# A change to a kernel

A Trainium2 kernel in Tile. Each change is traced through the code before it is run; then its result is given, and at the end why.

## The inputs

From the reference program:

~~~python
kernel_name = 'mk_xattn_ffn_d2_seqx_r4_788ec7'
~~~

The reference program's inputs, by name, type and shape:

~~~text
x: float32 [32, 128, 512]
ctx_2048: float32 [32, 128, 512]
L0_xattn_w: float32 [512]
L0_xattn_u: float32 [512]
L0_ffn_Wa: float32 [512, 1536]
L0_ffn_Wp: float32 [512, 512]
L0_ffn_w_std: float32 [16]
L0_ffn_w_rec: float32 [16]
L1_xattn_Wi: float32 [1536, 16]
L1_xattn_bi: float32 [16]
L1_xattn_Wf: float32 [1536, 16]
L1_xattn_bf: float32 [16]
L1_xattn_ln_scale: float32 [512]
L1_ffn_gate_w: float32 [512, 32]
L1_ffn_w_gate: float32 [32, 512, 192]
L1_ffn_w_up: float32 [32, 512, 192]
L1_ffn_w_down: float32 [32, 192, 512]
~~~

## The kernel

This version passes the check below. Parts that the changes do not touch are left out, as marked.

~~~python
import math
from contextlib import ExitStack
import concourse.bass as bass
import concourse.tile as tile
from concourse import mybir
from concourse.bass import IndirectOffsetOnAxis
from concourse.masks import make_identity
from concourse._compat import with_exitstack
F32 = mybir.dt.float32
U32 = mybir.dt.uint32
AF = mybir.ActivationFunctionType
ALU = mybir.AluOpType
AX = mybir.AxisListType
PSUM = bass.MemoryType.PSUM
DRAM = bass.MemoryType.DRAM
P = 128
B, T, C = 32, 128, 512
NC = C // P
GB = 4
NG = B // GB
GT = GB * T
NTOK = B * T
NT = NTOK // P
T1 = T + 1
H, D, DS, R = 16, 32, 24, 8
NHG = H // 4
E, K, INTER = 32, 8, 192
CAP = 2 * (NTOK * K // E)
BLK = 256
NBLK = (NTOK * K + E * (BLK - 1)) // BLK
HALVES = NBLK * 2
DUMP = NBLK * BLK
LOW = -1.0e38
MASKED = -3.0e38
OFF = float(1 << 20)
def flat(ap):
    return ap.rearrange("p b t -> p (b t)")
@with_exitstack
def xattn_ffn_kernel(ctx: ExitStack, tc: tile.TileContext, x, ctx_tok, ctx_ch, w0, u0, Wa, Wp, w_std, w_rec,
                     Wi, bi, Wf, bf, ln_scale, gate_w, w_up_gate, w_rest, out, dbg=None):
    nc = tc.nc
    SCALE = 1.0 / math.sqrt(D)
    dram = ctx.enter_context(tc.tile_pool(name="dram", bufs=1, space=DRAM))
    xn_d = dram.tile([NTOK, C], F32, name="xn_d")
    x3_d = dram.tile([NTOK, C], F32, name="x3_d")
    y_d = dram.tile([DUMP + 1, C], F32, name="y_d")
    tbl_d = [dram.tile([E * CAP, 1], F32, name=f"tbl_d{k}") for k in range(K)]
    const = ctx.enter_context(tc.tile_pool(name="const", bufs=1))
    ident = const.tile([P, P], F32, name="ident")
    make_identity(nc, ident)
    iota_e = const.tile([P, E], F32, name="iota_e")
    nc.gpsimd.iota(iota_e, [[1, E]], base=0, channel_multiplier=0, allow_small_or_imprecise_dtypes=True)
    pid = const.tile([P, 1], F32, name="pid")
    nc.gpsimd.iota(pid, [[0, 1]], base=0, channel_multiplier=1, allow_small_or_imprecise_dtypes=True)
    tokid = const.tile([P, NT], F32, name="tokid")
    nc.gpsimd.iota(tokid, [[P, NT]], base=0, channel_multiplier=1, allow_small_or_imprecise_dtypes=True)
    e_all = const.tile([P, NT, K], F32, name="e_all")
    rk_all = const.tile([P, NT, K], F32, name="rk_all")
    wk_all = const.tile([P, NT, K], F32, name="wk_all")
    cnt = const.tile([P, E], F32, name="cnt")
    zeros = const.tile([P, C], F32, name="zeros")
    nc.vector.memset(zeros, 0.0)
    for k in range(K):
        nc.sync.dma_start(tbl_d[k].rearrange("(p c) o -> p (c o)", p=P), zeros[:, : E * CAP // P])
    nc.sync.dma_start(y_d[DUMP : DUMP + 1, :], zeros[0:1, :])
    token_stages(tc, x, ctx_tok, ctx_ch, w0, u0, Wa, Wp, w_std, w_rec, Wi, bi, Wf, bf, ln_scale, gate_w,
                 xn_d, x3_d, tbl_d, ident, iota_e, tokid, e_all, rk_all, wk_all, cnt, SCALE, dbg)
    small = ctx.enter_context(tc.tile_pool(name="routes", bufs=1))
    ids = small.tile([P, HALVES], U32, name="ids")
    w_rows = small.tile([P, NBLK], U32, name="w_rows")
    r_rows = small.tile([P, NBLK], U32, name="r_rows")
    slots = small.tile([P, NT, K], U32, name="slots")
    routes(tc, tbl_d, iota_e, pid, e_all, rk_all, cnt, ids, w_rows, r_rows, slots)
    experts(tc, xn_d, y_d, w_up_gate, w_rest, ident, ids, w_rows, r_rows)
    combine(tc, x3_d, y_d, wk_all, slots, out)
@with_exitstack
def token_stages(ctx, tc, x, ctx_tok, ctx_ch, w0, u0, Wa, Wp, w_std, w_rec, Wi, bi, Wf, bf, ln_scale, gate_w,
                 xn_d, x3_d, tbl_d, ident, iota_e, tokid, e_all, rk_all, wk_all, cnt, SCALE, dbg):
    nc = tc.nc
    wpool = ctx.enter_context(tc.tile_pool(name="weights", bufs=1))
    mask_q = wpool.tile([P, P], F32, name="mask_q")
    nc.gpsimd.memset(mask_q, 0.0)
    nc.gpsimd.affine_select(out=mask_q, in_=mask_q, compare_op=ALU.is_ge, fill=MASKED, base=0,
                            pattern=[[-1, P]], channel_multiplier=1)
    mask_k = wpool.tile([P, P], F32, name="mask_k")
    nc.gpsimd.memset(mask_k, 0.0)
    nc.gpsimd.affine_select(out=mask_k, in_=mask_k, compare_op=ALU.is_ge, fill=MASKED, base=0,
                            pattern=[[1, P]], channel_multiplier=-1)
    before = wpool.tile([P, P], F32, name="before")
# ... lines 90 to 92 left out
    ones = wpool.tile([P, P], F32, name="ones")
    nc.gpsimd.memset(ones, 1.0)
    nident = wpool.tile([H, H], F32, name="nident")
    nc.vector.tensor_scalar(nident, ident[:H, :H], -1.0, None, ALU.mult)
    mhalf = wpool.tile([P, H], F32, name="mhalf")
    nc.gpsimd.memset(mhalf, -0.5)
    half = wpool.tile([P, H], F32, name="half")
    nc.gpsimd.memset(half, 0.5)
    keep = wpool.tile([H, GB, T], F32, name="keep")
    nc.gpsimd.memset(keep, 1.0)
    nc.gpsimd.memset(keep[:, :, 0:1], 0.0)
    drop = wpool.tile([H, GB, T], F32, name="drop")
    nc.gpsimd.memset(drop, 0.0)
    nc.gpsimd.memset(drop[:, :, 0:1], LOW)
    w_col = wpool.tile([P, NC], F32, name="w_col")
    nc.sync.dma_start(w_col, w0)
    u_col = wpool.tile([P, NC], F32, name="u_col")
    nc.sync.dma_start(u_col, u0)
    gap = wpool.tile([P, GB, T1], F32, name="gap")
    nc.gpsimd.memset(gap, 0.0)
    nc.gpsimd.memset(gap[:, :, 0:1], LOW)
    wp = wpool.tile([P, NC, C], F32, name="wp")
    nc.scalar.dma_start(wp, Wp.rearrange("(c p) n -> p c n", p=P))
    lns = wpool.tile([P, C], F32, name="lns")
    nc.scalar.dma_start(lns, ln_scale.partition_broadcast(P))
    gw = wpool.tile([P, NC, E], F32, name="gw")
    nc.scalar.dma_start(gw, gate_w.rearrange("(c p) e -> p c e", p=P))
    bi_col = wpool.tile([H, 1], F32, name="bi_col")
    nc.scalar.dma_start(bi_col, bi)
    bf_col = wpool.tile([48, 1], F32, name="bf_col")
    nc.scalar.dma_start(bf_col[32:48, :], bf)
    wq = wpool.tile([P, NC, H, D], F32, name="wq")
    wk = wpool.tile([P, NC, H, D], F32, name="wk")
    wv = wpool.tile([P, NC, C], F32, name="wv")
    wif = wpool.tile([P, 2 * NC, 48], F32, name="wif")
    with tc.tile_pool(name="prep", bufs=1) as prep:
        raw = prep.tile([P, NC, 3 * C], F32, name="raw")
        nc.scalar.dma_start(raw, Wa.rearrange("(c p) n -> p c n", p=P))
        s_std = prep.tile([P, H], F32, name="s_std")
        nc.scalar.dma_start(s_std, w_std.partition_broadcast(P))
        s_rec = prep.tile([P, H], F32, name="s_rec")
        nc.scalar.dma_start(s_rec, w_rec.partition_broadcast(P))
        swap = prep.tile([P, H], F32, name="swap")
        nc.vector.tensor_scalar(swap, s_rec, 0.1, None, ALU.is_gt)
        stay = prep.tile([P, H], F32, name="stay")
# ... lines 138 to 142 left out
        low = prep.tile([P, 2, H, R], F32, name="low")
        part = prep.tile([P, H, R], F32, name="part")
# ... lines 145 to 159 left out
        for i, w in enumerate((Wi, Wf)):
            rw = prep.tile([P, 3 * NC, H], F32, name=f"rw{i}")
# ... lines 162 to 164 left out
    xp = ctx.enter_context(tc.tile_pool(name="xp", bufs=2))
    ctp = ctx.enter_context(tc.tile_pool(name="ctp", bufs=1))
    cchp = ctx.enter_context(tc.tile_pool(name="cchp", bufs=2))
    xnp = ctx.enter_context(tc.tile_pool(name="xnp", bufs=2))
    xtp = ctx.enter_context(tc.tile_pool(name="xtp", bufs=2))
    kpp = ctx.enter_context(tc.tile_pool(name="kpp", bufs=1))
    wkp = ctx.enter_context(tc.tile_pool(name="wkp", bufs=2))
    qkvp = ctx.enter_context(tc.tile_pool(name="qkvp", bufs=1))
    atp = ctx.enter_context(tc.tile_pool(name="atp", bufs=2))
    gtp = ctx.enter_context(tc.tile_pool(name="gtp", bufs=1))
    sp = ctx.enter_context(tc.tile_pool(name="sp", bufs=2))
    ps_t = ctx.enter_context(tc.tile_pool(name="ps_t", bufs=2, space=PSUM))
    ps_m = ctx.enter_context(tc.tile_pool(name="ps_m", bufs=2, space=PSUM))
    ps_s = ctx.enter_context(tc.tile_pool(name="ps_s", bufs=3, space=PSUM))
    ps_a = ctx.enter_context(tc.tile_pool(name="ps_a", bufs=1, space=PSUM))
    def rstd_of(var, eps, n, name):
        r = sp.tile([P, n], F32, tag=f"rstd{n}", name=name)
        nc.vector.tensor_scalar(r, var, eps, None, ALU.add)
        nc.gpsimd.tensor_tensor(r, r, mhalf[:, :n], ALU.pow)
        return r
    def layernorm(xt, eps=1e-5):
        mv = sp.tile([P, GB, 2], F32, tag="mv", name="mv")
        for b in range(GB):
            st = sp.tile([P, 6], F32, tag="st", name="st")
            nc.vector.bn_stats(st, xt[:, b, :])
            nc.vector.bn_aggr(mv[:, b, :], st)
        rstd = rstd_of(mv[:, :, 1], eps, GB, "rstd")
        for b in range(GB):
            xn = xnp.tile([P, C], F32, tag="xn", name="xn")
            nc.vector.tensor_scalar(xn, xt[:, b, :], mv[:, b, 0:1], rstd[:, b : b + 1], ALU.subtract, ALU.mult)
            yield b, xn
    def transposed(src_of, n=NC):
        pt = ps_t.tile([P, n, P], F32, tag="tp", name="pt")
        for c in range(n):
            nc.tensor.transpose(pt[:, c, :], src_of(c), ident)
        return pt
    def normed_t(xt, each=None):
        xnT = xtp.tile([P, NC, GT], F32, tag="xnT", name="xnT")
        for b, xn in layernorm(xt):
            if each is not None:
                each(b, xn)
            pt = transposed(lambda c: xn[:, c * P : (c + 1) * P])
            nc.scalar.copy(xnT[:, :, b * T : (b + 1) * T], pt)
        return xnT
    def wkv(xt, vT):
        kp = kpp.tile([P, NC, GB, T1], F32, tag="kp", name="kp")
        nc.gpsimd.memset(kp[:, :, :, 0:1], LOW)
        for b, xn in layernorm(xt):
            pt = transposed(lambda c: xn[:, c * P : (c + 1) * P])
            nc.scalar.copy(kp[:, :, b, 1:], pt)
        for c in range(NC):
            k, v = kp[:, c], vT[:, c]
            kb, vb = k[:, :, 1:], v[:, :, 1:]
            u, w = u_col[:, c : c + 1], w_col[:, c : c + 1]
            decay = wkp.tile([P, GB, T1], F32, tag="wk", name="decay", bufs=7)
            nc.vector.tensor_scalar(decay, gap, w, None, ALU.add)
            o = wkp.tile([P, GB, T1], F32, tag="o", name="o")
            nc.vector.tensor_tensor_scan(flat(o), flat(decay), flat(k), 0.0, ALU.add, ALU.max)
            ob, oa = o[:, :, 0:T], o[:, :, 1:]
            no = wkp.tile([P, GB, T], F32, tag="wk", name="no", bufs=7)
            nc.vector.scalar_tensor_tensor(no, kb, u, ob, ALU.add, ALU.max)
            ae = wkp.tile([P, 2, GB, T], F32, tag="ae", name="ae")
            nc.gpsimd.tensor_tensor(ae[:, 0], ob, no, ALU.subtract)
            nc.vector.scalar_tensor_tensor(ae[:, 1], kb, u, no, ALU.add, ALU.subtract)
            aef = ae.rearrange("p a b t -> p (a b t)")
            nc.scalar.activation(aef, aef, AF.Exp)
            de = wkp.tile([P, 2, GB, T1], F32, tag="de", name="de")
            nc.gpsimd.memset(de[:, :, :, 0:1], LOW)
            nc.vector.scalar_tensor_tensor(de[:, 0, :, 1:], ob, w, oa, ALU.add, ALU.subtract)
            nc.gpsimd.tensor_tensor(de[:, 1, :, 1:], kb, oa, ALU.subtract)
            def_ = de.rearrange("p a b t -> p (a b t)")
            nc.scalar.activation(def_, def_, AF.Exp)
            ev = wkp.tile([P, GB, T1], F32, tag="wk", name="ev", bufs=7)
            nc.gpsimd.tensor_tensor(flat(ev), flat(de[:, 1]), flat(v), ALU.mult)
            p = wkp.tile([P, GB, T1], F32, tag="wk", name="p", bufs=7)
            nc.vector.tensor_tensor_scan(flat(p), flat(de[:, 0]), flat(ev), 0.0, ALU.mult, ALU.add)
            q = wkp.tile([P, GB, T1], F32, tag="wk", name="q", bufs=7)
            nc.vector.tensor_tensor_scan(flat(q), flat(de[:, 0]), flat(de[:, 1]), 0.0, ALU.mult, ALU.add)
            y = wkp.tile([P, GB, T], F32, tag="wk", name="y", bufs=7)
            nc.gpsimd.tensor_tensor(y, ae[:, 1], vb, ALU.mult)
            nc.vector.tensor_tensor(p[:, :, 0:T], p[:, :, 0:T], ae[:, 0], ALU.mult)
            nc.gpsimd.tensor_tensor(y, y, p[:, :, 0:T], ALU.add)
            nc.vector.tensor_tensor(q[:, :, 0:T], q[:, :, 0:T], ae[:, 0], ALU.mult)
            den = ae[:, 1]
            nc.gpsimd.tensor_tensor(den, den, q[:, :, 0:T], ALU.add)
            nc.vector.reciprocal(ae[:, 0], den)
            nc.vector.tensor_tensor(y, y, ae[:, 0], ALU.mult)
            pt = transposed(lambda b: y[:, b, :], GB)
            xs = xt[:, :, c * P : (c + 1) * P]
            nc.vector.tensor_tensor(xs, xs, pt, ALU.add)
    def attention(xt):
        xnT = normed_t(xt)
        qT = qkvp.tile([P, NHG, GT], F32, tag="qT", name="qT")
        kT = qkvp.tile([P, NHG, GT], F32, tag="kT", name="kT")
        for m in range(NHG):
            for w, to in ((wq, qT), (wk, kT)):
                pm = ps_m.tile([P, GT], F32, tag="mm", name="pm")
                for c in range(NC):
                    nc.tensor.matmul(pm, w[:, c, 4 * m : 4 * m + 4, :].rearrange("p h d -> p (h d)"), xnT[:, c, :],
                                     start=c == 0, stop=c == NC - 1)
                nc.any.tensor_copy(to[:, m, :], pm)
        v = qkvp.tile([P, GB, C], F32, tag="v", name="v")
        for b in range(GB):
            pm = ps_m.tile([P, C], F32, tag="mm", name="pm")
            for c in range(NC):
                nc.tensor.matmul(pm, xnT[:, c, b * T : (b + 1) * T], wv[:, c, :], start=c == 0, stop=c == NC - 1)
            nc.any.tensor_copy(v[:, b, :], pm)
        for b in range(GB):
            bs = slice(b * T, (b + 1) * T)
            py = ps_a.tile([P, H, D], F32, tag="acc", name="py")
            total = sp.tile([P, H], F32, tag="total", name="total")
            for j in range(4):
                js = slice(32 * j, 32 * j + 32)
                pa = ps_s.tile([P, NHG, T], F32, tag="sc", name="pa")
                for m in range(NHG):
                    nc.tensor.matmul(pa[:, m, :], qT[js, m, bs], kT[js, m, bs], start=True, stop=True)
                s = atp.tile([P, 4, T], F32, tag="at", name="s", bufs=8)
                nc.vector.scalar_tensor_tensor(s, pa, SCALE, mask_q.unsqueeze(1).to_broadcast([P, 4, T]), ALU.mult, ALU.add)
                top = sp.tile([P, 4], F32, tag="top", name="top", bufs=4)
                nc.vector.tensor_reduce(top, s, AX.X, ALU.max, negate=True)
                for m in range(NHG):
                    nc.scalar.activation(s[:, m, :], s[:, m, :], AF.Exp, bias=top[:, m : m + 1],
                                         accum_out=total[:, 4 * m + j : 4 * m + j + 1])
                pt = transposed(lambda m: s[:, m, :], NHG)
                eT = atp.tile([P, 4, T], F32, tag="at", name="eT", bufs=8)
                nc.any.tensor_copy(eT, pt)
                for m in range(NHG):
                    h = 4 * m + j
                    nc.tensor.matmul(py[:, h, :], eT[:, m, :], v[:, b, h * D : (h + 1) * D], start=True, stop=True)
            inv = sp.tile([P, H], F32, tag="inv", name="inv")
            nc.vector.reciprocal(inv, total)
            y = atp.tile([P, H, D], F32, tag="at", name="y", bufs=8)
            nc.vector.tensor_tensor(y, py, inv.unsqueeze(2).to_broadcast([P, H, D]), ALU.mult)
            yf = y.rearrange("p h d -> p (h d)")
            pt = transposed(lambda c: yf[:, c * P : (c + 1) * P])
            yT = atp.tile([P, NC, T], F32, tag="at", name="yT", bufs=8)
            nc.scalar.copy(yT, pt)
            pm = ps_m.tile([P, C], F32, tag="mm", name="pm")
            for c in range(NC):
                nc.tensor.matmul(pm, yT[:, c, :], wp[:, c, :], start=c == 0, stop=c == NC - 1)
            nc.vector.tensor_tensor(xt[:, b, :], xt[:, b, :], pm, ALU.add)
    def mlstm(xt, ct, cT):
        qT = normed_t(xt)
        pg = ps_m.tile([P, GB, T], F32, tag="mm", name="pg")
        for c in range(2 * NC):
            rhs = qT[:, c, :].rearrange("p (b t) -> p b t", b=GB) if c < NC else cT[:, c - NC, :, 1:]
            nc.tensor.matmul(pg[:48], wif[:, c, :], rhs, start=c == 0, stop=c == 2 * NC - 1)
        za = gtp.tile([48, GB, T], F32, tag="za", name="za")
        lt = gtp.tile([48, GB, T], F32, tag="lt", name="lt")
        z, a, l, top = za, za[:H], lt, lt[:H]
        nc.vector.tensor_scalar(z[32:48], pg[32:48], bf_col[32:48], None, ALU.add)
        nc.vector.scalar_tensor_tensor(l[32:48], z[32:48], -1.0, z[32:48], ALU.mult, ALU.max)
        nc.scalar.activation(l[32:48], l[32:48], AF.Exp, scale=-1.0)
        nc.scalar.activation(l[32:48], l[32:48], AF.Ln, bias=1.0)
        f = gtp.tile([H, GB, T], F32, tag="f", name="f")
# ... lines 320 to 324 left out
        pt = ps_t.tile([P, GB, 2, H], F32, tag="tp", name="ptg")
        for b in range(GB):
            nc.tensor.transpose(pt[:, b, 0, :], a[:, b, :], ident[:H, :H])
            nc.tensor.transpose(pt[:, b, 1, :], f[:, b, :], ident[:H, :H])
        aT = sp.tile([P, GB, H], F32, tag="aT", name="aT")
        nc.vector.tensor_copy(aT, pt[:, :, 0, :])
        least = sp.tile([P, GB, H], F32, tag="least", name="least")
        nc.scalar.activation(least, pt[:, :, 1, :], AF.Exp, scale=-1.0)
        for b in range(GB):
            bs = slice(b * T, (b + 1) * T)
            hs = atp.tile([P, H, D + 1], F32, tag="hs", name="hs")
            for j in range(4):
                js = slice(32 * j, 32 * j + 32)
                pb = ps_s.tile([P, NHG, T], F32, tag="sc", name="pb")
                for m in range(NHG):
                    h = 4 * m + j
                    nc.tensor.matmul(pb[:, m, :], nident[:, h : h + 1].to_broadcast([H, P]), top[:, b, :],
                                     start=True, stop=True)
                d = atp.tile([P, NHG, T], F32, tag="at", name="d", bufs=8)
                nc.vector.tensor_tensor(d, pb, mask_k.unsqueeze(1).to_broadcast([P, NHG, T]), ALU.add)
                for m in range(NHG):
                    h = 4 * m + j
                    nc.scalar.activation(d[:, m, :], d[:, m, :], AF.Exp, bias=aT[:, b, h : h + 1])
                pa = ps_s.tile([P, NHG, T], F32, tag="sc", name="pa")
                for m in range(NHG):
                    nc.tensor.matmul(pa[:, m, :], cT[js, m, b, 1:], qT[js, m, bs], start=True, stop=True)
                ctd = atp.tile([P, NHG, T], F32, tag="at", name="ctd", bufs=8)
                nc.vector.scalar_tensor_tensor(ctd, pa, SCALE, d, ALU.mult, ALU.mult)
                if j % 2 == 0:
                    ph = ps_a.tile([P, 2, NHG, D + 1], F32, tag="acc", name="ph")
                for m in range(NHG):
                    h = 4 * m + j
                    nc.tensor.matmul(ph[:, j % 2, m, :], ctd[:, m, :], ct[:, b, h * (D + 1) : (h + 1) * (D + 1)],
                                     start=True, stop=True)
                if j % 2 == 1:
                    nc.any.tensor_copy(hs.rearrange("p (m j) d -> p j m d", j=4)[:, j - 1 : j + 1], ph)
            n = sp.tile([P, H], F32, tag="n", name="n")
            nc.vector.scalar_tensor_tensor(n, hs[:, :, D], -1.0, hs[:, :, D], ALU.mult, ALU.max)
            nc.vector.tensor_tensor(n, n, least[:, b, :], ALU.max)
            nc.vector.tensor_scalar(n, n, 1e-6, None, ALU.add)
            nc.vector.reciprocal(n, n)
            hc = atp.tile([P, H, D], F32, tag="at", name="hc", bufs=8)
            nc.vector.tensor_tensor(hc, hs[:, :, 0:D], n.unsqueeze(2).to_broadcast([P, H, D]), ALU.mult)
            mu = sp.tile([P, H], F32, tag="mu", name="mu")
            nc.vector.tensor_reduce(mu, hc, AX.X, ALU.add)
            nc.vector.tensor_scalar(mu, mu, 1.0 / D, None, ALU.mult)
            nc.vector.tensor_tensor(hc, hc, mu.unsqueeze(2).to_broadcast([P, H, D]), ALU.subtract)
            sq = atp.tile([P, H, D], F32, tag="at", name="sq", bufs=8)
            nc.gpsimd.tensor_tensor(sq, hc, hc, ALU.mult)
            var = sp.tile([P, H], F32, tag="var", name="var")
            nc.vector.tensor_reduce(var, sq, AX.X, ALU.add)
            nc.vector.tensor_scalar(var, var, 1.0 / D, None, ALU.mult)
            rs = rstd_of(var, 1e-6, H, "rs")
            nc.vector.tensor_tensor(hc, hc, rs.unsqueeze(2).to_broadcast([P, H, D]), ALU.mult)
            hf = hc.rearrange("p h d -> p (h d)")
            nc.gpsimd.tensor_tensor(hf, hf, lns, ALU.mult)
            nc.gpsimd.tensor_tensor(xt[:, b, :], xt[:, b, :], hf, ALU.add)
    def router(g, xt):
        rows = slice(g * GT, (g + 1) * GT)
        nc.sync.dma_start(x3_d[rows, :].rearrange("(b p) c -> p b c", p=P), xt)
        def keep_rows(b, xn):
            nc.sync.dma_start(xn_d[(g * GB + b) * P : (g * GB + b + 1) * P, :], xn)
        xnT = normed_t(xt, keep_rows)
        pl = ps_m.tile([P, GB, E], F32, tag="mm", name="pl")
        for b in range(GB):
# ... lines 390 to 392 left out
        top = sp.tile([P, GB], F32, tag="rtop", name="rtop")
        nc.vector.tensor_reduce(top, pl, AX.X, ALU.max)
        pr = sp.tile([P, GB, E], F32, tag="pr", name="pr", bufs=1)
# ... lines 396 to 400 left out
        t8 = sp.tile([P, GB, K], F32, tag="t8", name="t8")
        ix = sp.tile([P, GB, K], U32, tag="ix", name="ix")
        mask = sp.tile([P, GB, E], F32, tag="mask", name="mask", bufs=1)
# ... lines 404 to 409 left out
        ws = sp.tile([P, GB], F32, tag="ws", name="ws")
# ... lines 411 to 413 left out
        pc = ps_m.tile([P, 2, GB, E], F32, tag="mm", name="pc")
        nc.tensor.matmul(pc[:, 0], before, mask, start=True, stop=True)
        nc.tensor.matmul(pc[:, 1], ones, mask, start=True, stop=True)
        rank = sp.tile([P, GB, E], F32, tag="rank", name="rank", bufs=1)
# ... lines 418 to 424 left out
        for b in range(0, GB, 2):
            es = e_all[:, g * GB + b : g * GB + b + 2, :]
            pick = atp.tile([P, 2, K, E], F32, tag="at", name="pick", bufs=8)
# ... lines 428 to 432 left out
        sl = sp.tile([P, GB, K], F32, tag="sl", name="sl")
        nc.vector.tensor_scalar(sl, rk_all[:, ts, :], float(CAP), OFF, ALU.is_ge, ALU.mult)
        nc.vector.tensor_tensor(sl, sl, rk_all[:, ts, :], ALU.add)
        nc.vector.scalar_tensor_tensor(sl, e_all[:, ts, :], float(CAP), sl, ALU.mult, ALU.add)
        si = sp.tile([P, GB, K], U32, tag="si", name="si")
        nc.vector.tensor_copy(si, sl)
        for b in range(GB):
            tok = tokid[:, g * GB + b : g * GB + b + 1]
            for k in range(K):
                nc.gpsimd.indirect_dma_start(tbl_d[k], IndirectOffsetOnAxis(si[:, b, k : k + 1], axis=0), tok, None,
                                             bounds_check=E * CAP - 1, oob_is_err=False)
    for g in range(NG):
        rows = slice(g * GT, (g + 1) * GT)
        xt = xp.tile([P, GB, C], F32, tag="xt", name="xt")
        nc.sync.dma_start(xt, x[rows, :].rearrange("(b p) c -> p b c", p=P))
        cT = cchp.tile([P, NC, GB, T1], F32, tag="cT", name="cT")
        nc.sync.dma_start(cT, ctx_ch[:, :, g * GB : (g + 1) * GB, :])
        ct = ctp.tile([P, GB, H * (D + 1)], F32, tag="ct", name="ct")
        nc.sync.dma_start(ct, ctx_tok[rows, :].rearrange("(b p) c -> p b c", p=P))
        for i, stage in enumerate((lambda: wkv(xt, cT), lambda: attention(xt), lambda: mlstm(xt, ct, cT))):
            stage()
            if dbg is not None and f"x{i}" in dbg:
                nc.sync.dma_start(dbg[f"x{i}"][rows, :].rearrange("(b p) c -> p b c", p=P), xt)
        router(g, xt)
@with_exitstack
def routes(ctx, tc, tbl_d, iota_e, pid, e_all, rk_all, cnt, ids, w_rows, r_rows, slots):
    nc = tc.nc
    rp = ctx.enter_context(tc.tile_pool(name="rp", bufs=1))
    lp = ctx.enter_context(tc.tile_pool(name="lp", bufs=2))
    ps = ctx.enter_context(tc.tile_pool(name="ps_r", bufs=1, space=PSUM))
    table = rp.tile([P, 4, P], F32, name="table")
    nc.sync.dma_start(table, tbl_d[0].rearrange("(c p i) o -> p c (i o)", p=P, c=4))
    for k in range(1, K):
        more = lp.tile([P, 4, P], F32, tag="more", name="more", bufs=4)
# ... lines 467 to 469 left out
    steps = rp.tile([P, nj], F32, name="steps")
    nc.gpsimd.iota(steps, [[BLK, nj]], base=0, channel_multiplier=0, allow_small_or_imprecise_dtypes=True)
    over = rp.tile([P, E, nj], F32, name="over")
    nc.vector.tensor_tensor(over, cnt.unsqueeze(2).to_broadcast([P, E, nj]),
                            steps.unsqueeze(1).to_broadcast([P, E, nj]), ALU.is_gt)
    nb = rp.tile([P, E], F32, name="nb")
    nc.vector.tensor_reduce(nb, over, AX.X, ALU.add)
    one = rp.tile([P, E], F32, name="one")
    nc.vector.memset(one, 1.0)
    ends = rp.tile([P, E], F32, name="ends")
    nc.vector.tensor_tensor_scan(ends, one, nb, 0.0, ALU.mult, ALU.add)
    starts = rp.tile([P, E], F32, name="starts")
    nc.vector.tensor_tensor(starts, ends, nb, ALU.subtract)
    biota = rp.tile([P, NBLK], F32, name="biota")
    nc.gpsimd.iota(biota, [[1, NBLK]], base=0, channel_multiplier=0, allow_small_or_imprecise_dtypes=True)
    past = rp.tile([P, NBLK, E], F32, name="past")
    nc.vector.tensor_tensor(past, ends.unsqueeze(1).to_broadcast([P, NBLK, E]),
                            biota.unsqueeze(2).to_broadcast([P, NBLK, E]), ALU.is_le)
    eb = rp.tile([P, NBLK], F32, name="eb")
    nc.vector.tensor_reduce(eb, past, AX.X, ALU.add)
    nc.vector.tensor_tensor(past, past, nb.unsqueeze(1).to_broadcast([P, NBLK, E]), ALU.mult)
    first = rp.tile([P, NBLK], F32, name="first")
    nc.vector.tensor_reduce(first, past, AX.X, ALU.add)
    nc.vector.tensor_tensor(biota, biota, first, ALU.subtract)
    hb = rp.tile([P, NBLK, 2], F32, name="hb")
# ... lines 495 to 498 left out
    for n, to in ((P, w_rows), (INTER - P, r_rows)):
        rf = lp.tile([P, NBLK], F32, tag="rf", name="rf")
        nc.vector.tensor_scalar(rf, eb, float(n), pid, ALU.mult, ALU.add)
        nc.vector.tensor_copy(to, rf)
    pick = rp.tile([P, 4, HALVES], F32, name="pick")
    pi = ps.tile([P, HALVES], F32, name="pi")
    cols = rp.tile([P, 4], F32, name="cols")
# ... lines 506 to 511 left out
    for g in range(NG):
        ts = slice(g * GB, (g + 1) * GB)
        mine = lp.tile([P, GB * K, E], F32, tag="mine", name="mine")
# ... lines 515 to 518 left out
        sf = lp.tile([P, GB * K], F32, tag="sf", name="sf")
        nc.vector.tensor_reduce(sf, mine, AX.X, ALU.add)
        rk = rk_all[:, ts, :].rearrange("p b k -> p (b k)")
        off = lp.tile([P, GB * K], F32, tag="off", name="off")
        nc.vector.tensor_scalar(off, rk, float(CAP), OFF, ALU.is_ge, ALU.mult)
        nc.vector.tensor_tensor(sf, sf, rk, ALU.add)
        nc.vector.tensor_tensor(sf, sf, off, ALU.add)
        nc.vector.tensor_scalar(sf, sf, float(DUMP), None, ALU.min)
        nc.vector.tensor_copy(slots[:, ts, :].rearrange("p b k -> p (b k)"), sf)
@with_exitstack
def experts(ctx, tc, xn_d, y_d, w_up_gate, w_rest, ident, ids, w_rows, r_rows):
    nc = tc.nc
    wp = ctx.enter_context(tc.tile_pool(name="ew", bufs=4))
    xp = ctx.enter_context(tc.tile_pool(name="ex", bufs=3))
    ps_t = ctx.enter_context(tc.tile_pool(name="eps_t", bufs=2, space=PSUM))
    ps_h = ctx.enter_context(tc.tile_pool(name="eps_h", bufs=2, space=PSUM))
    ps_y = ctx.enter_context(tc.tile_pool(name="eps_y", bufs=2, space=PSUM))
    R2 = INTER - P
    for b in range(NBLK):
        xg = xp.tile([P, 2, C], F32, tag="xg", name="xg", bufs=4)
        for h in range(2):
            nc.gpsimd.indirect_dma_start(xg[:, h, :], None, xn_d,
                                         IndirectOffsetOnAxis(ids[:, 2 * b + h : 2 * b + h + 1], axis=0),
                                         bounds_check=NTOK - 1, oob_is_err=True)
        wt = wp.tile([P, NC * 2 * INTER + C], F32, tag="wt", name="wt")
        nc.gpsimd.indirect_dma_start(wt, None, w_up_gate, IndirectOffsetOnAxis(w_rows[:, b : b + 1], axis=0),
                                     bounds_check=E * P - 1, oob_is_err=True)
        wr = wp.tile([R2, C], F32, tag="wr", name="wr")
        nc.gpsimd.indirect_dma_start(wr, None, w_rest, IndirectOffsetOnAxis(r_rows[:R2, b : b + 1], axis=0),
                                     bounds_check=E * R2 - 1, oob_is_err=True)
        xT = xp.tile([P, NC, BLK], F32, tag="xT", name="xT")
        for h in range(2):
            pt = ps_t.tile([P, NC, P], F32, tag="etp", name="pt")
            for c in range(NC):
                nc.tensor.transpose(pt[:, c, :], xg[:, h, c * P : (c + 1) * P], ident)
            nc.any.tensor_copy(xT[:, :, h * P : (h + 1) * P], pt)
        ph = ps_h.tile([P, 4, BLK], F32, tag="eh", name="ph")
        for m in range(3):
            for c in range(NC):
                at = c * 2 * INTER + m * P
                nc.tensor.matmul(ph[:, m, :], wt[:, at : at + P], xT[:, c, :], start=c == 0, stop=c == NC - 1)
        sg = xp.tile([P, 2, BLK], F32, tag="sg", name="sg")
        nc.scalar.activation(sg[:, 0, :], ph[:, 0, :], AF.Silu)
        nc.scalar.activation(sg[R2:, 1, :], ph[:R2, 1, :], AF.Silu)
        hT = xp.tile([P, 2, BLK], F32, tag="hT", name="hT")
        nc.vector.tensor_tensor(hT[:, 0, :], sg[:, 0, :], ph[:, 2, :], ALU.mult)
        nc.vector.tensor_tensor(hT[:R2, 1, :], sg[R2:, 1, :], ph[R2:, 1, :], ALU.mult)
        ys = xp.tile([P, 2, C], F32, tag="ys", name="ys")
        for h in range(2):
            hs = slice(h * P, (h + 1) * P)
            py = ps_y.tile([P, C], F32, tag="ey", name="py")
            nc.tensor.matmul(py, hT[:, 0, hs], wt[:, NC * 2 * INTER :], start=True, stop=False)
            nc.tensor.matmul(py, hT[:R2, 1, hs], wr, start=False, stop=True)
            nc.any.tensor_copy(ys[:, h, :], py)
        nc.sync.dma_start(y_d[b * BLK : (b + 1) * BLK, :].rearrange("(h p) c -> p h c", p=P), ys)
@with_exitstack
def combine(ctx, tc, x3_d, y_d, wk_all, slots, out):
    nc = tc.nc
    cp = ctx.enter_context(tc.tile_pool(name="cp", bufs=4))
    for t in range(NT):
        rows = slice(t * P, (t + 1) * P)
        acc = cp.tile([P, C], F32, tag="acc", name="acc")
        nc.sync.dma_start(acc, x3_d[rows, :])
        for k in range(K):
            yk = cp.tile([P, C], F32, tag="yk", name="yk", bufs=12)
            nc.gpsimd.indirect_dma_start(yk, None, y_d, IndirectOffsetOnAxis(slots[:, t, k : k + 1], axis=0),
                                         bounds_check=DUMP, oob_is_err=True)
            nc.vector.scalar_tensor_tensor(acc, yk, wk_all[:, t, k : k + 1], acc, ALU.mult, ALU.add)
        nc.sync.dma_start(out[rows, :], acc)
def laid_out(i):
    import numpy as np
    ctx_ = np.asarray(i["ctx_2048"])
# ... lines 591 to 616 left out
def kernel(**inputs):
# ... lines 618 to 622 left out
    for name, a in laid_out(inputs).items():
        a = np.ascontiguousarray(a)
        arrays[f"in_{name}"] = a
        args.append(nc.dram_tensor(f"in_{name}", a.shape, mybir.dt.from_np(a.dtype), kind="ExternalInput").ap())
    args.append(nc.dram_tensor("out_0", (NTOK, C), F32, kind="ExternalOutput").ap())
# ... lines 628 to 632 left out
~~~

## The check

Each version is built for the chip and then run in the instruction-level simulator with its race detector on. The run must end, and the outputs must be finite and agree with the reference within bounds. A version can fail by a data race, a semaphore race, a deadlock, NaN or inf, wrong values, a read of memory that it has not written, or a refusal by the build. The simulator fills memory that was never written with NaN and refuses most reads of bytes that still belong to an earlier tile. Tile gives a tile its slot at its first write; tiles of one tag take their slots in the order in which the code first writes them, while other ready work may be reordered; a deadlock over slots is found when the kernel is built.

## Change 1, to the kernel above

~~~diff
--- before.py
+++ after.py
@@ -212,6 +212,7 @@
         for b, xn in layernorm(xt):
             pt = transposed(lambda c: xn[:, c * P : (c + 1) * P])
             nc.scalar.copy(kp[:, :, b, 1:], pt)
+            yield
         for c in range(NC):
             k, v = kp[:, c], vT[:, c]
             kb, vb = k[:, :, 1:], v[:, :, 1:]
@@ -226,12 +227,14 @@
             ae = wkp.tile([P, 2, GB, T], F32, tag="ae", name="ae")
             nc.gpsimd.tensor_tensor(ae[:, 0], ob, no, ALU.subtract)
             nc.vector.scalar_tensor_tensor(ae[:, 1], kb, u, no, ALU.add, ALU.subtract)
+            yield
             aef = ae.rearrange("p a b t -> p (a b t)")
             nc.scalar.activation(aef, aef, AF.Exp)
             de = wkp.tile([P, 2, GB, T1], F32, tag="de", name="de")
             nc.gpsimd.memset(de[:, :, :, 0:1], LOW)
             nc.vector.scalar_tensor_tensor(de[:, 0, :, 1:], ob, w, oa, ALU.add, ALU.subtract)
             nc.gpsimd.tensor_tensor(de[:, 1, :, 1:], kb, oa, ALU.subtract)
+            yield
             def_ = de.rearrange("p a b t -> p (a b t)")
             nc.scalar.activation(def_, def_, AF.Exp)
             ev = wkp.tile([P, GB, T1], F32, tag="wk", name="ev", bufs=7)
@@ -240,18 +243,29 @@
             nc.vector.tensor_tensor_scan(flat(p), flat(de[:, 0]), flat(ev), 0.0, ALU.mult, ALU.add)
             q = wkp.tile([P, GB, T1], F32, tag="wk", name="q", bufs=7)
             nc.vector.tensor_tensor_scan(flat(q), flat(de[:, 0]), flat(de[:, 1]), 0.0, ALU.mult, ALU.add)
+            yield
             y = wkp.tile([P, GB, T], F32, tag="wk", name="y", bufs=7)
             nc.gpsimd.tensor_tensor(y, ae[:, 1], vb, ALU.mult)
             nc.vector.tensor_tensor(p[:, :, 0:T], p[:, :, 0:T], ae[:, 0], ALU.mult)
             nc.gpsimd.tensor_tensor(y, y, p[:, :, 0:T], ALU.add)
             nc.vector.tensor_tensor(q[:, :, 0:T], q[:, :, 0:T], ae[:, 0], ALU.mult)
+            yield
             den = ae[:, 1]
             nc.gpsimd.tensor_tensor(den, den, q[:, :, 0:T], ALU.add)
             nc.vector.reciprocal(ae[:, 0], den)
             nc.vector.tensor_tensor(y, y, ae[:, 0], ALU.mult)
+            yield
             pt = transposed(lambda b: y[:, b, :], GB)
             xs = xt[:, :, c * P : (c + 1) * P]
             nc.vector.tensor_tensor(xs, xs, pt, ALU.add)
+    def pipelined(*stages):
+        items = [(b, j) for b in range(GB) for j in range(4)]
+        kept = [None] * len(items)
+        for t in range(len(items) + len(stages) - 1):
+            for k in reversed(range(len(stages))):
+                if 0 <= t - k < len(items):
+                    kept[t - k] = stages[k](*items[t - k], kept[t - k])
+            yield
     def attention(xt):
         xnT = normed_t(xt)
         qT = qkvp.tile([P, NHG, GT], F32, tag="qT", name="qT")
@@ -269,40 +283,56 @@
             for c in range(NC):
                 nc.tensor.matmul(pm, xnT[:, c, b * T : (b + 1) * T], wv[:, c, :], start=c == 0, stop=c == NC - 1)
             nc.any.tensor_copy(v[:, b, :], pm)
-        for b in range(GB):
-            bs = slice(b * T, (b + 1) * T)
-            py = ps_a.tile([P, H, D], F32, tag="acc", name="py")
-            total = sp.tile([P, H], F32, tag="total", name="total")
-            for j in range(4):
-                js = slice(32 * j, 32 * j + 32)
-                pa = ps_s.tile([P, NHG, T], F32, tag="sc", name="pa")
-                for m in range(NHG):
-                    nc.tensor.matmul(pa[:, m, :], qT[js, m, bs], kT[js, m, bs], start=True, stop=True)
-                s = atp.tile([P, 4, T], F32, tag="at", name="s", bufs=8)
-                nc.vector.scalar_tensor_tensor(s, pa, SCALE, mask_q.unsqueeze(1).to_broadcast([P, 4, T]), ALU.mult, ALU.add)
-                top = sp.tile([P, 4], F32, tag="top", name="top", bufs=4)
-                nc.vector.tensor_reduce(top, s, AX.X, ALU.max, negate=True)
-                for m in range(NHG):
-                    nc.scalar.activation(s[:, m, :], s[:, m, :], AF.Exp, bias=top[:, m : m + 1],
-                                         accum_out=total[:, 4 * m + j : 4 * m + j + 1])
-                pt = transposed(lambda m: s[:, m, :], NHG)
-                eT = atp.tile([P, 4, T], F32, tag="at", name="eT", bufs=8)
-                nc.any.tensor_copy(eT, pt)
-                for m in range(NHG):
-                    h = 4 * m + j
-                    nc.tensor.matmul(py[:, h, :], eT[:, m, :], v[:, b, h * D : (h + 1) * D], start=True, stop=True)
+        yield
+        def scores(b, j, _):
+            js, bs = slice(32 * j, 32 * j + 32), slice(b * T, (b + 1) * T)
+            pa = ps_s.tile([P, NHG, T], F32, tag="sc", name="pa")
+            for m in range(NHG):
+                nc.tensor.matmul(pa[:, m, :], qT[js, m, bs], kT[js, m, bs], start=True, stop=True)
+            return pa
+        def exps(b, j, pa):
+            if j == 0:
+                totals[b] = sp.tile([P, H], F32, tag="total", name="total", bufs=3)
+            s = atp.tile([P, NHG, T], F32, tag="at", name="s", bufs=8)
+            nc.vector.scalar_tensor_tensor(s, pa, SCALE, mask_q.unsqueeze(1).to_broadcast([P, NHG, T]), ALU.mult, ALU.add)
+            top = sp.tile([P, NHG], F32, tag="top", name="top", bufs=4)
+            nc.vector.tensor_reduce(top, s, AX.X, ALU.max, negate=True)
+            for m in range(NHG):
+                h = 4 * m + j
+                nc.scalar.activation(s[:, m, :], s[:, m, :], AF.Exp, bias=top[:, m : m + 1],
+                                     accum_out=totals[b][:, h : h + 1])
+            return s
+        def turned(b, j, s):
+            pt = transposed(lambda m: s[:, m, :], NHG)
+            eT = atp.tile([P, NHG, T], F32, tag="at", name="eT", bufs=8)
+            nc.any.tensor_copy(eT, pt)
+            return eT
+        def applied(b, j, eT):
+            if j == 0:
+                sums[b] = ps_a.tile([P, H, D], F32, tag="acc", name="py")
+            py = sums[b]
+            for m in range(NHG):
+                h = 4 * m + j
+                nc.tensor.matmul(py[:, h, :], eT[:, m, :], v[:, b, h * D : (h + 1) * D], start=True, stop=True)
+            if j < 3:
+                return None
             inv = sp.tile([P, H], F32, tag="inv", name="inv")
-            nc.vector.reciprocal(inv, total)
+            nc.vector.reciprocal(inv, totals[b])
             y = atp.tile([P, H, D], F32, tag="at", name="y", bufs=8)
             nc.vector.tensor_tensor(y, py, inv.unsqueeze(2).to_broadcast([P, H, D]), ALU.mult)
-            yf = y.rearrange("p h d -> p (h d)")
-            pt = transposed(lambda c: yf[:, c * P : (c + 1) * P])
+            return y.rearrange("p h d -> p (h d)")
+        def projected(b, j, y):
+            if j < 3:
+                return
+            pt = transposed(lambda c: y[:, c * P : (c + 1) * P])
             yT = atp.tile([P, NC, T], F32, tag="at", name="yT", bufs=8)
             nc.scalar.copy(yT, pt)
             pm = ps_m.tile([P, C], F32, tag="mm", name="pm")
             for c in range(NC):
                 nc.tensor.matmul(pm, yT[:, c, :], wp[:, c, :], start=c == 0, stop=c == NC - 1)
             nc.vector.tensor_tensor(xt[:, b, :], xt[:, b, :], pm, ALU.add)
+        totals, sums = {}, {}
+        yield from pipelined(scores, exps, turned, applied, projected)
     def mlstm(xt, ct, cT):
         qT = normed_t(xt)
         pg = ps_m.tile([P, GB, T], F32, tag="mm", name="pg")
@@ -330,34 +360,44 @@
         nc.vector.tensor_copy(aT, pt[:, :, 0, :])
         least = sp.tile([P, GB, H], F32, tag="least", name="least")
         nc.scalar.activation(least, pt[:, :, 1, :], AF.Exp, scale=-1.0)
-        for b in range(GB):
-            bs = slice(b * T, (b + 1) * T)
-            hs = atp.tile([P, H, D + 1], F32, tag="hs", name="hs")
-            for j in range(4):
-                js = slice(32 * j, 32 * j + 32)
-                pb = ps_s.tile([P, NHG, T], F32, tag="sc", name="pb")
-                for m in range(NHG):
-                    h = 4 * m + j
-                    nc.tensor.matmul(pb[:, m, :], nident[:, h : h + 1].to_broadcast([H, P]), top[:, b, :],
-                                     start=True, stop=True)
-                d = atp.tile([P, NHG, T], F32, tag="at", name="d", bufs=8)
-                nc.vector.tensor_tensor(d, pb, mask_k.unsqueeze(1).to_broadcast([P, NHG, T]), ALU.add)
-                for m in range(NHG):
-                    h = 4 * m + j
-                    nc.scalar.activation(d[:, m, :], d[:, m, :], AF.Exp, bias=aT[:, b, h : h + 1])
-                pa = ps_s.tile([P, NHG, T], F32, tag="sc", name="pa")
-                for m in range(NHG):
-                    nc.tensor.matmul(pa[:, m, :], cT[js, m, b, 1:], qT[js, m, bs], start=True, stop=True)
-                ctd = atp.tile([P, NHG, T], F32, tag="at", name="ctd", bufs=8)
-                nc.vector.scalar_tensor_tensor(ctd, pa, SCALE, d, ALU.mult, ALU.mult)
-                if j % 2 == 0:
-                    ph = ps_a.tile([P, 2, NHG, D + 1], F32, tag="acc", name="ph")
-                for m in range(NHG):
-                    h = 4 * m + j
-                    nc.tensor.matmul(ph[:, j % 2, m, :], ctd[:, m, :], ct[:, b, h * (D + 1) : (h + 1) * (D + 1)],
-                                     start=True, stop=True)
-                if j % 2 == 1:
-                    nc.any.tensor_copy(hs.rearrange("p (m j) d -> p j m d", j=4)[:, j - 1 : j + 1], ph)
+        yield
+        def products(b, j, _):
+            js, bs = slice(32 * j, 32 * j + 32), slice(b * T, (b + 1) * T)
+            pb = ps_s.tile([P, NHG, T], F32, tag="sc", name="pb")
+            for m in range(NHG):
+                h = 4 * m + j
+                nc.tensor.matmul(pb[:, m, :], nident[:, h : h + 1].to_broadcast([H, P]), top[:, b, :],
+                                 start=True, stop=True)
+            pa = ps_s.tile([P, NHG, T], F32, tag="sc", name="pa")
+            for m in range(NHG):
+                nc.tensor.matmul(pa[:, m, :], cT[js, m, b, 1:], qT[js, m, bs], start=True, stop=True)
+            return pb, pa
+        def weighed(b, j, both):
+            pb, pa = both
+            d = atp.tile([P, NHG, T], F32, tag="at", name="d", bufs=8)
+            nc.vector.tensor_tensor(d, pb, mask_k.unsqueeze(1).to_broadcast([P, NHG, T]), ALU.add)
+            for m in range(NHG):
+                h = 4 * m + j
+                nc.scalar.activation(d[:, m, :], d[:, m, :], AF.Exp, bias=aT[:, b, h : h + 1])
+            w = atp.tile([P, NHG, T], F32, tag="at", name="w", bufs=8)
+            nc.vector.scalar_tensor_tensor(w, pa, SCALE, d, ALU.mult, ALU.mult)
+            return w
+        def applied(b, j, w):
+            if j == 0:
+                heads[b] = atp.tile([P, H, D + 1], F32, tag="hs", name="hs")
+            if j % 2 == 0:
+                sums[b] = ps_a.tile([P, 2, NHG, D + 1], F32, tag="acc", name="ph")
+            ph = sums[b]
+            for m in range(NHG):
+                h = 4 * m + j
+                nc.tensor.matmul(ph[:, j % 2, m, :], w[:, m, :], ct[:, b, h * (D + 1) : (h + 1) * (D + 1)],
+                                 start=True, stop=True)
+            if j % 2 == 1:
+                nc.any.tensor_copy(heads[b].rearrange("p (m j) d -> p j m d", j=4)[:, j - 1 : j + 1], ph)
+        def normalized(b, j, _):
+            if j < 3:
+                return
+            hs = heads[b]
             n = sp.tile([P, H], F32, tag="n", name="n")
             nc.vector.scalar_tensor_tensor(n, hs[:, :, D], -1.0, hs[:, :, D], ALU.mult, ALU.max)
             nc.vector.tensor_tensor(n, n, least[:, b, :], ALU.max)
@@ -379,6 +419,8 @@
             hf = hc.rearrange("p h d -> p (h d)")
             nc.gpsimd.tensor_tensor(hf, hf, lns, ALU.mult)
             nc.gpsimd.tensor_tensor(xt[:, b, :], xt[:, b, :], hf, ALU.add)
+        heads, sums = {}, {}
+        yield from pipelined(products, weighed, applied, normalized)
     def router(g, xt):
         rows = slice(g * GT, (g + 1) * GT)
         nc.sync.dma_start(x3_d[rows, :].rearrange("(b p) c -> p b c", p=P), xt)
@@ -441,19 +483,36 @@
             for k in range(K):
                 nc.gpsimd.indirect_dma_start(tbl_d[k], IndirectOffsetOnAxis(si[:, b, k : k + 1], axis=0), tok, None,
                                              bounds_check=E * CAP - 1, oob_is_err=False)
-    for g in range(NG):
+    def load(g):
         rows = slice(g * GT, (g + 1) * GT)
         xt = xp.tile([P, GB, C], F32, tag="xt", name="xt")
         nc.sync.dma_start(xt, x[rows, :].rearrange("(b p) c -> p b c", p=P))
         cT = cchp.tile([P, NC, GB, T1], F32, tag="cT", name="cT")
         nc.sync.dma_start(cT, ctx_ch[:, :, g * GB : (g + 1) * GB, :])
+        return xt, cT
+    def rest(g, xt, cT):
+        rows = slice(g * GT, (g + 1) * GT)
         ct = ctp.tile([P, GB, H * (D + 1)], F32, tag="ct", name="ct")
         nc.sync.dma_start(ct, ctx_tok[rows, :].rearrange("(b p) c -> p b c", p=P))
-        for i, stage in enumerate((lambda: wkv(xt, cT), lambda: attention(xt), lambda: mlstm(xt, ct, cT))):
-            stage()
-            if dbg is not None and f"x{i}" in dbg:
+        for i, stage in enumerate((attention(xt), mlstm(xt, ct, cT))):
+            if dbg is not None:
                 nc.sync.dma_start(dbg[f"x{i}"][rows, :].rearrange("(b p) c -> p b c", p=P), xt)
+            yield from stage
+        if dbg is not None:
+            nc.sync.dma_start(dbg["x2"][rows, :].rearrange("(b p) c -> p b c", p=P), xt)
         router(g, xt)
+    now = load(0)
+    for _ in wkv(*now):
+        pass
+    for g in range(NG):
+        after = load(g + 1) if g + 1 < NG else None
+        beside = wkv(*after) if after else iter(())
+        for i, _ in enumerate(rest(g, *now)):
+            if i % 4 != 3:
+                next(beside, None)
+        for _ in beside:
+            pass
+        now = after
 @with_exitstack
 def routes(ctx, tc, tbl_d, iota_e, pid, e_all, rk_all, cnt, ids, w_rows, r_rows, slots):
     nc = tc.nc
@@ -528,13 +587,13 @@
 @with_exitstack
 def experts(ctx, tc, xn_d, y_d, w_up_gate, w_rest, ident, ids, w_rows, r_rows):
     nc = tc.nc
-    wp = ctx.enter_context(tc.tile_pool(name="ew", bufs=4))
+    wp = ctx.enter_context(tc.tile_pool(name="ew", bufs=5))
     xp = ctx.enter_context(tc.tile_pool(name="ex", bufs=3))
     ps_t = ctx.enter_context(tc.tile_pool(name="eps_t", bufs=2, space=PSUM))
     ps_h = ctx.enter_context(tc.tile_pool(name="eps_h", bufs=2, space=PSUM))
     ps_y = ctx.enter_context(tc.tile_pool(name="eps_y", bufs=2, space=PSUM))
     R2 = INTER - P
-    for b in range(NBLK):
+    def gathered(b):
         xg = xp.tile([P, 2, C], F32, tag="xg", name="xg", bufs=4)
         for h in range(2):
             nc.gpsimd.indirect_dma_start(xg[:, h, :], None, xn_d,
@@ -552,6 +611,8 @@
             for c in range(NC):
                 nc.tensor.transpose(pt[:, c, :], xg[:, h, c * P : (c + 1) * P], ident)
             nc.any.tensor_copy(xT[:, :, h * P : (h + 1) * P], pt)
+        return xT, wt, wr
+    def hidden(xT, wt, wr):
         ph = ps_h.tile([P, 4, BLK], F32, tag="eh", name="ph")
         for m in range(3):
             for c in range(NC):
@@ -563,6 +624,8 @@
         hT = xp.tile([P, 2, BLK], F32, tag="hT", name="hT")
         nc.vector.tensor_tensor(hT[:, 0, :], sg[:, 0, :], ph[:, 2, :], ALU.mult)
         nc.vector.tensor_tensor(hT[:R2, 1, :], sg[R2:, 1, :], ph[R2:, 1, :], ALU.mult)
+        return hT, wt, wr
+    def down(b, hT, wt, wr):
         ys = xp.tile([P, 2, C], F32, tag="ys", name="ys")
         for h in range(2):
             hs = slice(h * P, (h + 1) * P)
@@ -571,6 +634,14 @@
             nc.tensor.matmul(py, hT[:R2, 1, hs], wr, start=False, stop=True)
             nc.any.tensor_copy(ys[:, h, :], py)
         nc.sync.dma_start(y_d[b * BLK : (b + 1) * BLK, :].rearrange("(h p) c -> p h c", p=P), ys)
+    g, h = gathered(0), None
+    for b in range(NBLK):
+        g_after = gathered(b + 1) if b + 1 < NBLK else None
+        h_now = hidden(*g)
+        if h is not None:
+            down(b - 1, *h)
+        g, h = g_after, h_now
+    down(NBLK - 1, *h)
 @with_exitstack
 def combine(ctx, tc, x3_d, y_d, wk_all, slots, out):
     nc = tc.nc
~~~

### Trace

1. Hunks, in diff order.
 - `wkv` becomes a generator: one `yield` in its layernorm loop and five per chunk `c`.
 - `pipelined` is new: 16 items `(b, j)`, stages run latest stage first.
 - `attention` splits into five stages using `sc` (3 banks), `acc` (1), `tp` (2), `mm` (2), tag `at` (8); `total` goes from 2 to 3 buffers.
 - `mlstm` splits into four stages using `sc`, `acc`, `at`, `hs` (2).
 - The group loop becomes `load`, `rest` and a driver that steps `wkv` of group g+1 beside group g.
 - `experts`: pool `ew` goes from 4 to 5 buffers; `gathered`, `hidden`, `down` are skewed by one block.

2. Do the generators run their bodies at the right time? `wkv(*after)` and the pair `(attention(xt), mlstm(xt, ct, cT))` run nothing when made. `rest` drains attention with `yield from stage` before mlstm's `normed_t(xt)`. `router(g, xt)` has no yield and runs on the last resumption, which `enumerate` forces. Group 0 is drained by `for _ in wkv(*now): pass`.

3. Step counts. `wkv` yields 4 + 4·5 = 24 times, so call 25 finishes it. Attention yields 1 + (16+5−1) = 21, mlstm 1 + (16+4−1) = 20, together 41. Indices with `i % 4 == 3` number 10, leaving 31 calls, so `wkv` ends during mlstm. The drain loop covers any leftover. For g = 7 `beside` is `iter(())` and `now` becomes None, unused.

4. Attention data flow. At tick 0 only `scores(0,0,None)` runs. At tick 1 `exps` takes item 0's `pa`, then `scores` makes item 1's. At tick 4 the order is projected(0), applied(1), turned(2), exps(3), scores(4). At tick 19 only projected(15) runs. Each `kept[t - k]` holds the preceding stage's value: `pa`, `s`, `eT`, then None or `yf`; `projected` returns early at `j < 3`. `totals, sums = {}, {}` is set before the first stage call.

5. Attention slots. Could a first write wait on a reader that comes later? `sc`: `exps` of the old item precedes `scores` of the new one, so one tile is held at entry against 3. `acc`: item (b,3) reads `py` into `y` in the same call; (b+1,0) comes a tick later, so one bank suffices. `total`: (b+1,0) and (b+1,1) run `exps` before `reciprocal(inv, totals[b])`; two live against 3. `at`: at most `s`, `eT`, `y` and `yT` overlap, against 8. Program order is therefore an order in which every slot is obtainable.

6. Are all 16 columns of `totals[b]` written before they are read? `exps` for j = 0..3 writes `h = 4 * m + j`, m = 0..3, covering 0..15. `applied(b,3)` runs two ticks after `exps(b,3)`. The same cover holds for `py[:, h, :]`.

7. Mlstm flow. `products` writes `pb` and `pa`; `weighed` next tick reads both before `products` writes again, so at most two of three `sc` banks are held. `ph`: allocated at even j, both halves filled, copied at odd j before the next even j. Item (b,2) takes the single bank after (b,1)'s copy. `heads[b]` is allocated at j = 0, copied into at j = 1 and 3, read in `normalized` one tick after; `normalized(b,3)` precedes `applied(b+1,0)`, so `hs` needs one of its two slots. `sums[b]` is overwritten at j = 2 only after the first pair's copy has been recorded.

8. Do several matmul groups in one bank disturb each other? In attention and mlstm every group into `pa`, `pb`, `py` and `ph` is a single matmul with `start=True, stop=True` on its own columns. The Trainium skill's PSUM page says a first matmul clears written bits and not data, so finished columns survive. True accumulations, such as `pm`, own their bank until stopped and issue no `yield` midway.

9. Interleaving on shared tags. `wkv` shares `mv`, `st`, `rstd4`, `xn` and `tp` with the other group. Each `pt` and `xn` is written and consumed between yields. `mv` and `rstd` of `wkv` span its first four steps, at i = 0, 1, 2, 4, all inside attention's pipeline, where no other layernorm runs; 2 buffers hold. The `wk`, `o`, `ae`, `de` and `kp` tags belong to `wkv` alone, whose internal order is unchanged. The mlstm body before its yield may contain unseen accesses (partly left out), but no yield shows in the diff there.

10. Group tiles. `xt` and `cT` have 2 buffers. `load(g+1)` comes after `router(g-1)`, the last reader of the older `xt`; `cT` of g−1 ended in mlstm. `ct` has one buffer; its load in `rest(g)` follows mlstm(g−1). `kp` has one; `wkv(g+1)` starts after `wkv(g)` was drained.

11. Space in token_stages is near 208 KiB = 212992 bytes, so it is added without padding. Weights 45304; xp 16384, ctp 8448, cchp 16512, xnp 4096, xtp 16384, kpp 8256, wkp 35024, qkvp 24576, atp 20608, gtp 6144, together 156432; const 6020. Printed `sp` tags: rstd4 32, rstd16 128, mv 64, st 48, total 192, top 64, inv 128, aT/least 1024, n/mu/var 384, rtop/ws 64, pr/mask/rank 1536, t8/ix/sl/si 1024, together 4688. Total 212444, leaving 548. The Trainium skill's SBUF page gives about 208 KiB usable. The change adds 64 bytes; rounding is not added, so a small risk stays.

12. Experts space. `wt` 8192 plus `wr` 2048 is 10240; times 5 is 51200. `ex` holds 16 + 12 + 6 + 6 + 12 KiB. About 102 KiB sits well under the limit.

13. Experts order. Trip 0: gathered(1), hidden(0), no down. Trip 1: gathered(2), hidden(1), down(0). The last trip (158) gathers nothing, then hidden(158), down(157); `down(158)` follows. Live `wt` at gathered(b+1): b−1, b, b+1, three of five; `xT` two of three; `hT` two of three. Loop variable `h` inside `gathered` and `down` is local. Tuples of three unpack correctly into `hidden(*g)` and `down(b, *h)`.

14. Operands: new `[P, NHG, T]` shapes equal the old `[P, 4, T]`; engines and memories do not change, and GpSimd receives no PSUM operand. All accesses stay in Tile tiles, which carry their dependencies.

15. No data, slot or naming fault was found. The riskiest new access is the single `acc` bank under the skew, closed by `y` or the `ph` copy being issued before the next allocation. The 64-byte growth is the remaining doubt. The forecast is a pass.

Verdict before the run: it passes the check (chance of passing: 87 in 100).

### Result

The version was refused by the build.

~~~text
ValueError: Not enough space for pool "sp" with 4.75 kb per partition, max_allocated=0 in MemoryType.SB. There was 4.6875 kb per partition left
  Pool allocated at kernel.py:175
  line 700, in kernel: xattn_ffn_kernel(tc, *args)
~~~

## Trying a fix

The message says that pool "sp" asks 4.75 kb (4864 bytes) per partition where 4.6875 kb (4800 bytes) is left, so it is 64 bytes short. Step 11 left this as a small risk. The change sets one larger count in "sp": `total` is `[P, H]` F32, 16 * 4 = 64 bytes, and goes from two buffers to `bufs=3`. With two, the request is exactly 4800. A repair must give back 64 bytes. The third buffer is not needed: `exps(b+1,0)` first writes its `total` at tick 4b+5, `applied(b,3)` reads `totals[b]` at tick 4b+6, and `totals[b-1]` was read at tick 4b+2. At most two are live, so the default two of the pool serve and no other tag has to shrink.

~~~diff
--- before.py
+++ after.py
@@ -293,5 +293,5 @@
         def exps(b, j, pa):
             if j == 0:
-                totals[b] = sp.tile([P, H], F32, tag="total", name="total", bufs=3)
+                totals[b] = sp.tile([P, H], F32, tag="total", name="total")
             s = atp.tile([P, NHG, T], F32, tag="at", name="s", bufs=8)
             nc.vector.scalar_tensor_tensor(s, pa, SCALE, mask_q.unsqueeze(1).to_broadcast([P, NHG, T]), ALU.mult, ALU.add)
~~~

Pool "sp" drops by 64 bytes to 4800, exactly the 4.6875 kb left, as in the version before the change; no other pool of `token_stages` grew. The third `total` always finds its slot's last reader earlier in program order, so two buffers cannot deadlock. The fit leaves no spare byte. The remaining risk is a fault in the interleaving or in `experts`; the slot counts there hold. Chance of passing: 90 in 100.

The patched version passed the check.

The patched version passed, so `sp` fits with two `total` buffers, and the order on the shared slots holds in the check. It was not run on a chip. The patch cures the fault for the check. It gives up only the third buffer that the change had added; the skew and the interleaving stay. Shrinking another tile would also free 64 bytes, but the code shows no other buffer that the change added to `sp`.

## Why change 1 failed

A pool must fit in the space that the pools before it leave, which comes from the message. Tile pads each SBUF slot to 32 bytes per partition. That adds 32 bytes for `rstd4`, 16 for `st`, 64 for `top` and 64 for `rtop` with `ws` to step 11's sum for `sp`, and so gives the requested size. Before the change, `total` took the pool's default of two buffers, and `sp` just fitted.

On a chip. The build refuses this version, so no program exists and nothing reaches a chip.

The trace in hindsight. Step 11 went wrong. It came near the cause, noting that "The change adds 64 bytes" and a remainder of 548. However, it added "without padding" and then called the risk small.

Padding every slot to 32 bytes raises `sp` by 176, const by 28 for `pid`, weights by 104, and `wkp` by 144 for its 2064-byte tiles. That is 452 in all and leaves 96 bytes instead of 548. The message shows 160 fewer bytes free than this padded sum, and the printed lines do not account for those. At a margin of 96 bytes, any growth deserved to be treated as the main risk.

Step 5 had itself found "two live against 3". The trace thus held the ground for dropping the third buffer, but did not connect it with the space sum. Step 15 then named the `acc` bank as the riskiest access. Step 5 also said that (b+1,1) runs `exps` before `reciprocal(inv, totals[b])`, which is false. Both fall in tick 4b+6, where `pipelined` runs `applied(b, 3)` first, so only `exps(b+1, 0)` comes before it. The count of two live tiles holds all the same, and the patched version passed with two buffers.

To carry over. When a change raises `bufs`, or adds or enlarges a tile, in a kernel whose SBUF pools almost fill the partition, add every slot rounded up to 32 bytes per partition, and treat even one 64-byte buffer as a possible refusal.
